# A change to a kernel

A Trainium2 kernel in raw Bass. Each change is traced through the code before it is run; then its result is given, and at the end why.

## The inputs

From the reference program:

~~~python
kernel_name = 'mk_recurrent_d1_jaxref_r8_5989d0'
_drawn_inputs = setup_inputs
def setup_inputs(seed: int=0):
    np.random.seed(seed)
    _w = jnp.asarray
    def _L0_attn_setup():
        import jax, jax.numpy as jnp
        import numpy as np
        import math
        B, S, DM = (1, 256, 512)
        H, HKV, HD = (32, 8, 128)
        EPS = 1e-06
        NEG_INF = -1e+30
        def _alibi_slopes(n_heads: int) -> np.ndarray:
            start = 2 ** (-2 ** (-(math.log2(n_heads) - 3)))
            return np.array([start * start ** i for i in range(n_heads)], dtype=np.float32)
        def _rmsnorm(t, w):
            tf = t.astype(jnp.float32)
            inv = jax.lax.rsqrt(jnp.mean(tf * tf, axis=-1, keepdims=True) + EPS)
            return (tf * inv * w).astype(t.dtype)
        key = jax.random.key(seed)
        ks = jax.random.split(key, 5)
        std = 0.02
        return {'x': jax.random.normal(ks[0], (B, S, DM), dtype=jnp.float32), 'Wq': jax.random.normal(ks[1], (H * HD, DM), dtype=jnp.float32) * std, 'Wk': jax.random.normal(ks[2], (HKV * HD, DM), dtype=jnp.float32) * std, 'Wv': jax.random.normal(ks[3], (HKV * HD, DM), dtype=jnp.float32) * std, 'Wo': jax.random.normal(ks[4], (H * HD, DM), dtype=jnp.float32).T * (std / math.sqrt(2 * 32)), 'q_norm_w': jnp.ones((HD,), dtype=jnp.float32), 'k_norm_w': jnp.ones((HD,), dtype=jnp.float32)}
    _L0_attn_in = _L0_attn_setup()
    def _L0_ffn_setup():
        import jax, jax.numpy as jnp
        import numpy as np
        ALPHA = 32
        R = 16
        SCALING = ALPHA / R
        key = jax.random.key(seed)
        k1, k2, k3, k4 = jax.random.split(key, 4)
        B_, S, D = (4, 256, 512)
        H, r, O = (8, R, 512)
        x = jax.random.normal(k1, (B_, S, D), dtype=jnp.float32)
        A = jax.random.normal(k2, (H, r, D), dtype=jnp.float32) * 0.02
        Bm = jax.random.normal(k3, (H, O, r), dtype=jnp.float32) * 0.02
        Wr = jax.random.normal(k4, (H, D), dtype=jnp.float32) * 0.02
        br = jnp.zeros((H,), dtype=jnp.float32)
        return {'x': x, 'A': A, 'B': Bm, 'Wr': Wr, 'br': br}
    _L0_ffn_in = _L0_ffn_setup()
    _d = {'L0_attn_x': _L0_attn_in['x'], 'L0_attn_Wq': _L0_attn_in['Wq'], 'L0_attn_Wk': _L0_attn_in['Wk'], 'L0_attn_Wv': _L0_attn_in['Wv'], 'L0_attn_Wo': _L0_attn_in['Wo'], 'L0_attn_q_norm_w': _L0_attn_in['q_norm_w'], 'L0_attn_k_norm_w': _L0_attn_in['k_norm_w'], 'L0_ffn_A': _L0_ffn_in['A'], 'L0_ffn_B': _L0_ffn_in['B'], 'L0_ffn_Wr': _L0_ffn_in['Wr'], 'L0_ffn_br': _L0_ffn_in['br']}
    _x0 = _d['L0_attn_x']
    _d['L0_attn_x'] = jax.random.normal(jax.random.fold_in(jax.random.key(seed), 1), (2, 512, 512), dtype=_x0.dtype)
    del _x0
    return _d
def setup_inputs(seed=0):
    import zlib
    import numpy as np
    out = dict(_drawn_inputs(seed))
    spreads = {'L0_attn_q_norm_w': (1.0, 0.6), 'L0_attn_k_norm_w': (1.0, 0.6), 'L0_ffn_br': (0.0, 0.8)}
    factors = {'L0_attn_Wq': 8.0,
     'L0_attn_Wk': 8.0,
     'L0_attn_Wv': 8.0,
     'L0_attn_Wo': 8.0,
     'L0_ffn_A': 8.0,
     'L0_ffn_B': 8.0,
     'L0_ffn_Wr': 8.0}
    for name, (base, spread) in spreads.items():
        noise = np.random.default_rng([zlib.crc32(name.encode()), seed]).standard_normal(out[name].shape)
        drawn = base * np.exp(spread * noise) if base else spread * noise
        out[name] = jnp.asarray(drawn.astype(out[name].dtype))
    for name, factor in factors.items():
        out[name] = (out[name] * factor).astype(out[name].dtype)
    return out
~~~

## The kernel

This version passes the check below. Parts that the changes do not touch are left out, as marked.

~~~python
from contextlib import ExitStack
import numpy as np
import concourse.bass as bass
from concourse import mybir
F32 = mybir.dt.float32
F32R = mybir.dt.float32r
ALU = mybir.AluOpType
ACT = mybir.ActivationFunctionType
AX = mybir.AxisListType
P = 128
BATCH, SEQ, DM = 2, 512, 512
HEADS, GROUPS, HD = 32, 8, 128
HPG = HEADS // GROUPS
QB = SEQ // P
BLOCKS = BATCH * QB
UNITS = GROUPS * BLOCKS
KC = DM // P
QW = HPG * HD
NORMED = HPG + 1
QK = NORMED * HD
QKV = QK + HD
EXPERTS, RANK = 8, 16
LOW = EXPERTS * RANK
AW = 256
FFN_SCALE = 2.0 * EXPERTS
LN_EPS, RMS_EPS = 1e-5, 1e-6
MASKED = 1e30
HUGE = 3e38
WARMING = 21
BY_PE = BLOCKS - 1
TURNS = (QB - 1, *range(QB - 1))
SILU_SLOT = 4
REST_SLOT = 6
FINISH = {5: (0, 1), 6: (2, 3), 7: (4,), 8: (5,)}
QUAD = 32
QUADS = P // QUAD
LO_BY_DVE = (2, 3)
C_IDENT = 0
C_DIST = C_IDENT + P
C_SLOPE = C_DIST + SEQ
C_FACTOR = C_SLOPE + HEADS
C_END = C_FACTOR + GROUPS * NORMED
def constants():
    import math
    start = 2 ** (-2 ** (-(math.log2(HEADS) - 3)))
    slopes = np.array([start * start ** i for i in range(HEADS)], dtype=np.float32)
    c = np.zeros((P, C_END), np.float32)
    c[:, C_IDENT:C_DIST] = np.eye(P)
    d = np.arange(P)[:, None] + (SEQ - P) - np.arange(SEQ)[None, :]
    c[:, C_DIST:C_SLOPE] = np.where(d < 0, MASKED, d)
    c[:, C_SLOPE:C_FACTOR] = slopes
    f = np.ones((GROUPS, NORMED))
# ... lines 53 to 55 left out
def counter(per_unit):
    n = len(per_unit)
    def value(g, t, e):
        return g * sum(per_unit) + (t // n) * sum(per_unit) + sum(per_unit[:t % n]) + e
    return value
ONE = counter([1] * BLOCKS)
TWO = counter([2] * BLOCKS)
PER_HEAD = counter([HPG] * BLOCKS)
PER_KEY_BLOCK = counter([i + 1 for i in range(QB)] * BATCH)
PER_BATCH = counter(([1] + [0] * (QB - 1)) * BATCH)
LO_POOL = counter([1, 2, 3, QB - len(LO_BY_DVE)] * BATCH)
LO_DVE = counter([0, 0, 0, len(LO_BY_DVE)] * BATCH)
WRITTEN = counter([16 * QUADS] * BLOCKS)
MOVED = counter([32] * BLOCKS)
K_AND_Q_LO = counter(([1] + [2] * (QB - 1)) * BATCH)
def keys_of(t):
    return t % QB + 1
def build(nc, x, wqkv, wo, aw, bt, br, qkw, consts, y):
    with ExitStack() as ctx:
        def sb(name, shape, dt=F32):
            return ctx.enter_context(nc.sbuf_tensor(name, [P, *shape], dt))
        def psum(name, shape):
            return ctx.enter_context(nc.psum_tensor(name, [P, *shape], F32))
        def sem(name):
            return ctx.enter_context(nc.semaphore(name))
# ... lines 81 to 87 left out
        w_hi, w_lo = (sb(f"w_{p}", [KC, QKV], F32R) for p in ("hi", "lo"))
# ... lines 89 to 99 left out
        turning = nc.dram_tensor("turning", (2, QUADS, P, SEQ), F32, kind="Internal").ap()
# ... lines 101 to 154 left out
        w_loaded = sem("w_loaded")
# ... lines 156 to 164 left out
        xt_turned = sem("xt_turned")
        xt_hi_done = sem("xt_hi_done")
        xt_lo_done = sem("xt_lo_done")
        aw_zeroed = sem("aw_zeroed")
        ffn_hi_done = sem("ffn_hi_done")
        ffn_lo_done = sem("ffn_lo_done")
        low_done = sem("low_done")
        logits_done = sem("logits_done")
        route_done = sem("route_done")
        route_inv_done = sem("route_inv_done")
        low_scaled = sem("low_scaled")
        low_turned = sem("low_turned")
        lt_hi_done = sem("lt_hi_done")
        lt_lo_done = sem("lt_lo_done")
        gate_in_done = sem("gate_in_done")
        gate_in_kept = sem("gate_in_kept")
        gate_done = sem("gate_done")
        w_hi_done = sem("w_hi_done")
        w_lo_done = sem("w_lo_done")
        wo_hi_done = sem("wo_hi_done")
        wo_lo_done = sem("wo_lo_done")
        slope_set = sem("slope_set")
        factor_set = sem("factor_set")
        qkv_ready = sem("qkv_ready")
        squares_ready = sem("squares_ready")
        sums_ready = sem("sums_ready")
        mean_sq_ready = sem("mean_sq_ready")
        inv_rms_ready = sem("inv_rms_ready")
        inv_ready = sem("inv_ready")
        qk_norm_ready = sem("qk_norm_ready")
        v_hi_ready = sem("v_hi_ready")
        v_lo_ready = sem("v_lo_ready")
        qk_turned = sem("qk_turned")
        qk_hi_ready = sem("qk_hi_ready")
        k_full_ready = sem("k_full_ready")
# ... lines 200 to 205 left out
        probs_ready = sem("probs_ready")
        probs_squared = sem("probs_squared")
        probs_written = [sem(f"probs_written{pair}") for pair in range(2)]
        probs_moved = sem("probs_moved")
# ... lines 210 to 224 left out
        def pipeline(eng, slot):
            with eng.Fori(0, GROUPS - 1) as g:
                for t in range(3, BLOCKS + 3):
                    slot(g, t, GROUPS)
            for t in range(3, BLOCKS + 3):
                slot(GROUPS - 1, t, 1)
        def here(t, left):
            return 0 <= t < BLOCKS * left
        def by_pe(t, left):
            return left == 1 and t == BY_PE
        def moved_block(t, j):
            return moved[t % 2][:, :, :, j * P // 2:(j + 1) * P // 2]
        def by_quad(part, j):
            return part[:, j, :].rearrange("p (a s n) -> p a s n", a=QUADS, s=2)
        def mixed(u, left):
            return mixed_by_head if by_pe(u, left) else mixed_by_quad
        def o_part(part, u, left):
            by_head = part[:, :, :]
            return by_head if by_pe(u, left) else by_head.rearrange("p h (a n) -> p h a n", a=QUADS)
        def out_bank(u, left):
            return qkv_ps[:, 0, :] if left == 1 and u == BLOCKS - 2 else out_ps[:, :]
        block = ctx.enter_context(nc.Block())
        @block.sync
        def _(sp):
            def load_x(t):
                sp.dma_start(x_sb[:, t, :], x[t * P:(t + 1) * P, :]).then_inc(x_loaded[t], 16)
            def load_w(c):
                sp.dma_start(w_raw[:, c, :], wqkv[0:1, :, c * QKV:(c + 1) * QKV].rearrange("a p n -> p (a n)")).then_inc(w_first[c], 16)
# ... lines 253 to 269 left out
            def move_probs(g, t):
                i, to = t % QB, moved[t % 2]
                n = (i + 1) * P // 2
                for pair in range(2):
                    sp.wait_ge(probs_squared, TWO(g, t, pair + 1))
                    for q in range(QUADS):
                        sp.dma_start(turning[t % 2, q, :, pair * n:(pair + 1) * n].rearrange("(k r) n -> r k n", k=QUADS),
# ... lines 277 to 281 left out
            def next_w(g, chunks):
                sp.wait_ge(w_lo_done, g * KC + KC)
                for c in chunks:
                    sp.dma_start(w_raw[:, c, :], wqkv[bass.ds(g + 1, 1), :, c * QKV:(c + 1) * QKV].rearrange("a p n -> p (a n)")).then_inc(w_loaded, 16)
            def next_wo(g, half):
                sp.wait_ge(wo_lo_done, g * HPG + HPG)
                sp.dma_start(wo_raw[:, 2 * half:2 * half + 2, :].rearrange("p c n -> p (c n)"),
                             wo[bass.ds(g + 1, 1), :, 2 * half * DM:2 * (half + 1) * DM].rearrange("a p n -> p (a n)")).then_inc(wo_loaded, 16)
            def slot(g, t, left):
                if here(t, left) and not by_pe(t, left):
                    move_probs(g, t)
                if left > 1 and t in (3, 4):
                    next_w(g, range(2 * (t - 3), 2 * (t - 3) + 2))
                if left > 1 and t in (6, 7):
                    next_wo(g, t - 6)
                if left == 1 and t == 3:
                    sp.wait_ge(w_lo_done, GROUPS * KC)
                    sp.dma_start(w_raw[:, :, :].rearrange("p c n -> p (c n)").rearrange("p (t n) -> p t n", n=DM),
                                 x[0:(BLOCKS - 2) * P, :].rearrange("(t p) n -> p t n", p=P)).then_inc(x_again, 16)
                if left == 1 and t == 5:
                    sp.wait_ge(wo_lo_done, GROUPS * HPG)
                    sp.dma_start(wo_raw[:, 0:2, :], x[(BLOCKS - 2) * P:BLOCKS * P, :].rearrange("(t p) n -> p t n", p=P)).then_inc(x_again, 16)
# ... lines 304 to 317 left out
        def _(pool):
# ... lines 319 to 321 left out
            def inverse_std(t):
                pool.wait_ge(var_done, t + 1)
                nc.gpsimd.tensor_tensor(rstd[:, t:t + 1], var_eps[:, t:t + 1], minus_half[:, 0:1], ALU.pow).then_inc(rstd_done, 1)
            def split_w(group, chunks=range(KC)):
                for c in chunks:
                    pool.wait_ge(w_hi_done, group * KC + (c + 1))
                    nc.gpsimd.tensor_tensor(w_lo[:, c, :], w_raw[:, c, :], w_hi[:, c, :].bitcast(F32),
                                            ALU.subtract).then_inc(w_lo_done, 1)
            def split_wo(group, heads):
                for h in heads:
                    pool.wait_ge(wo_hi_done, group * HPG + (h + 1))
                    nc.gpsimd.tensor_tensor(wo_lo[:, h, :], wo_raw[:, h, :], wo_hi[:, h, :].bitcast(F32),
                                            ALU.subtract).then_inc(wo_lo_done, 1)
            def inverse_rms(g, u):
                pool.wait_ge(mean_sq_ready, ONE(g, u, 1))
                nc.gpsimd.tensor_tensor(inv_rms[:, :], mean_sq[:, :], minus_half[:, 0:NORMED],
                                        ALU.pow).then_inc(inv_rms_ready, 1)
            def turned_lo(g, t):
                for j in range(t % QB + 1):
                    if t % QB < QB - 1 or j not in LO_BY_DVE:
                        pool.wait_ge(pt_hi_ready, PER_KEY_BLOCK(g, t, j + 1))
                        nc.gpsimd.tensor_tensor(by_quad(pt_lo, j), moved_block(t, j), by_quad(pt_hi, j).bitcast(F32),
                                                ALU.subtract).then_inc(pt_lo_by_pool, 1)
            def finish_y(m):
                if m == 0:
                    pool.wait_ge(gate_done, 1)
                    pool.wait_ge(x_again, 32)
                pool.wait_ge(acc_ready, 1 + ONE(GROUPS - 1, m, 1))
                nc.gpsimd.tensor_tensor(acc[:, m, :], acc[:, m, :], gate[:, m, :], ALU.mult).then_inc(gated_ready, 1)
                pool.wait_ge(gated_ready, m + 1)
                nc.gpsimd.tensor_tensor(acc[:, m, :], acc[:, m, :], x_late[m], ALU.add).then_inc(y_ready, 1)
            def start_last_y():
                for k, m in enumerate((BLOCKS - 2, BLOCKS - 1)):
                    nc.gpsimd.tensor_tensor(acc[:, m, :], acc[:, m, :], gate[:, m, :], ALU.mult).then_inc(rest_gated, 1)
                    pool.wait_ge(rest_gated, k + 1)
                    nc.gpsimd.tensor_tensor(x_late[m], x_late[m], acc[:, m, :], ALU.add).then_inc(rest_ready, 1)
            def slot(g, t, left):
                w_due = t % BLOCKS in (5, 6) and here(t - t % BLOCKS + BLOCKS, left)
                if w_due and t % BLOCKS == 6:
                    split_w(g + 1, range(1, KC))
                if t % BLOCKS == 2 and here(t, left) and t > 2:
                    split_wo(g + t // BLOCKS, range(0, HPG))
                if here(t - 1, left) and not by_pe(t - 1, left):
                    turned_lo(g, t - 1)
                if w_due and t % BLOCKS == 5:
                    split_w(g + 1, range(0, 1))
                if here(t + 2, left):
                    inverse_rms(g, t + 2)
                if left == 1:
                    for m in FINISH.get(t, ()):
                        finish_y(m)
                    if t == REST_SLOT:
                        start_last_y()
            inverse_std(0)
            split_w(0, range(1))
            inverse_std(1)
            inverse_std(2)
            inverse_rms(0, 0)
            for t in range(3, 6):
                inverse_std(t)
            inverse_rms(0, 1)
            for t in range(6, BLOCKS):
                inverse_std(t)
            split_wo(0, range(0, 2))
            inverse_rms(0, 2)
            inverse_rms(0, 3)
            split_wo(0, range(2, HPG))
            turned_lo(0, 0)
            slot(0, 2, GROUPS)
            pipeline(pool, slot)
        @block.scalar
        def _(act):
            def split_w(group, chunks):
                if 0 in chunks:
                    act.wait_ge(w_loaded, group * 16 * KC)
                for c in chunks:
                    nc.scalar.activation(w_hi[:, c, :], w_raw[:, c, :], ACT.Copy).then_inc(w_hi_done, 1)
            def split_first_w(chunks):
                for c in chunks:
                    act.wait_ge(w_first[c], 16)
                    nc.scalar.activation(w_hi[:, c, :], w_raw[:, c, :], ACT.Copy).then_inc(w_hi_done, 1)
            def split_wo(group, heads):
                act.wait_ge(wo_loaded, group * 32 + 16)
                for h in heads:
                    nc.scalar.activation(wo_hi[:, h, :], wo_raw[:, h, :], ACT.Copy).then_inc(wo_hi_done, 1)
            def turned_x_hi(t):
                act.wait_ge(xt_turned, t + 1)
                nc.scalar.activation(xt_hi[:, :, t * P:(t + 1) * P],
                                     turn_ps[:, t % 2, :].rearrange("p (c n) -> p c n", c=KC),
                                     ACT.Copy).then_inc(xt_hi_done, 1)
            def route_exp(p):
                act.wait_ge(logits_done, 2 * p + 2)
                for b in range(2):
                    nc.scalar.activation(route[:, b, :], logits[:, b, :], ACT.Exp, bias=logit_max[:, b:b + 1], scale=-1.0,
                                         accum_out=route_sum[:, b:b + 1]).then_inc(route_done, 1)
            def turned_low_hi(p):
                act.wait_ge(low_turned, p + 1)
                nc.scalar.activation(lt_hi[:, p % 2, :, :], lt_ps[p], ACT.Copy).then_inc(lt_hi_done, 1)
            def keep_gate_in(t):
                act.wait_ge(gate_in_done, t + 1)
                nc.scalar.activation(gate[:, t, :], gate_ps[t][:, :], ACT.Copy, scale=FFN_SCALE).then_inc(gate_in_kept, 1)
            def gates():
                nc.scalar.activation(gate[:, :, :], gate[:, :, :], ACT.Silu).then_inc(gate_done, 1)
            def exponentials(g, t, heads):
                n = keys_of(t) * P
                for h in heads:
                    act.wait_ge(biased_ready, PER_HEAD(g, t, h + 1))
                    nc.scalar.activation(probs[:, h, 0:n], probs[:, h, 0:n], ACT.Exp, bias=neg_max[:, h:h + 1],
                                         scale=-1.0, accum_out=total[:, h:h + 1]).then_inc(exp_ready, 1)
            def normalize_probs(g, t, heads):
                n = keys_of(t) * P
                act.wait_ge(recip_ready, TWO(g, t, heads[0] // 2 + 1))
                for h in heads:
                    nc.scalar.activation(probs[:, h, 0:n], probs[:, h, 0:n], ACT.Copy,
                                         scale=recip[:, h:h + 1]).then_inc(probs_ready, 1)
            def mixed_hi(g, u, left):
                act.wait_ge(mix_ready, ONE(g, u, 1))
                nc.scalar.activation(o_part(o_hi, u, left), mixed(u, left), ACT.Copy).then_inc(o_hi_ready, 1)
            def turned_qk_hi(g, u):
                b, ui = u // QB % BATCH, u % QB
                q_ps, k_ps = turn_ps[:, 0, :], turn_ps[:, 1, 0:P]
                act.wait_ge(qk_turned, TWO(g, u, 1))
                nc.scalar.activation(q_hi[:, :] if ui > 0 else q_full[:, :], q_ps, ACT.Copy, scale=qkw_sb[:, 0:1]).then_inc(qk_hi_ready, 1)
                act.wait_ge(qk_turned, TWO(g, u, 2))
                if ui == 0:
                    nc.scalar.activation(k_full[:, :], k_ps, ACT.Copy, scale=qkw_sb[:, 1:2]).then_inc(k_full_ready, 1)
                nc.scalar.activation(k_hi[:, b, ui * P:(ui + 1) * P], k_ps, ACT.Copy, scale=qkw_sb[:, 1:2]).then_inc(qk_hi_ready, 1)
            def square_qk(g, u):
                act.wait_ge(qkv_ready, ONE(g, u, 1))
                nc.scalar.activation(squares[:, :, :].rearrange("p h d -> p (h d)"), qkv_flat[:, 0:QK],
                                     ACT.Square).then_inc(squares_ready, 1)
            def value_hi(g, u):
                nc.scalar.activation(v_hi[:, u // QB % BATCH, u % QB, :], v_ps, ACT.Copy).then_inc(v_hi_ready, 1)
            def moved_hi(g, t):
                act.wait_ge(probs_moved, MOVED(g, t, 32))
                if t > 0:
                    act.wait_ge(mix_ready, ONE(g, t, 0))
                for j in range(t % QB + 1):
                    nc.scalar.activation(by_quad(pt_hi, j), moved_block(t, j), ACT.Copy).then_inc(pt_hi_ready, 1)
            def turned_hi(n):
                act.wait_ge(probs_turned, n + 1)
                nc.scalar.activation(pt_hi[:, TURNS[n], :], turn_ps[:, n % 2, :], ACT.Copy).then_inc(pt_hi_ready, 1)
            def slot(g, t, left):
                w_due = t % BLOCKS in (5, 6) and here(t - t % BLOCKS + BLOCKS, left)
                wo_due = t % BLOCKS == 2 and here(t, left) and t > 2
                if here(t, left):
                    exponentials(g, t, range(0, 2))
                if w_due and t % BLOCKS == 6:
                    split_w(g + 1, range(1, 2))
                if here(t, left):
                    normalize_probs(g, t, range(0, 2))
                    exponentials(g, t, range(2, HPG))
                if w_due and t % BLOCKS == 6:
                    split_w(g + 1, range(2, 3))
                if wo_due:
                    act.wait_ge(out_ready, ONE(g, t - 2, 0))
                    split_wo(g + t // BLOCKS, range(0, 2))
                if here(t - 2, left) and not by_pe(t - 2, left):
                    mixed_hi(g, t - 2, left)
                if here(t, left):
                    normalize_probs(g, t, range(2, HPG))
                if w_due and t % BLOCKS == 6:
                    split_w(g + 1, range(3, KC))
                if wo_due:
                    split_wo(g + t // BLOCKS, range(2, HPG))
                if here(t + 1, left):
                    turned_qk_hi(g, t + 1)
                if here(t - 1, left) and not by_pe(t - 1, left):
                    moved_hi(g, t - 1)
                if here(t + 2, left):
                    square_qk(g, t + 2)
                    value_hi(g, t + 2)
                if w_due and t % BLOCKS == 5:
                    split_w(g + 1, range(0, 1))
                if left == 1:
                    if t == SILU_SLOT:
                        gates()
                    if t == BLOCKS:
                        for n in range(QB):
                            turned_hi(n)
                        mixed_hi(g, BLOCKS - 1, left)
            split_first_w(range(0, 1))
            turned_x_hi(0)
            split_first_w(range(1, KC))
            turned_x_hi(1)
            act.wait_ge(ffn_loaded, 16)
            act.wait_ge(aw_zeroed, 3)
            nc.scalar.activation(aw_hi[:, :, 0:LOW + EXPERTS], aw_raw[:, :, :], ACT.Copy).then_inc(ffn_hi_done, 1)
            square_qk(0, 0)
            value_hi(0, 0)
            act.wait_ge(bt_loaded, 16)
            nc.scalar.activation(bt_hi, bt_raw, ACT.Copy).then_inc(ffn_hi_done, 1)
            route_exp(0)
            turned_x_hi(2)
            turned_x_hi(3)
            square_qk(0, 1)
            value_hi(0, 1)
            turned_low_hi(0)
            act.wait_ge(small_loaded, 48)
            turned_qk_hi(0, 0)
            turned_x_hi(4)
# ... lines 523 to 531 left out
            split_wo(0, range(0, 2))
            square_qk(0, 2)
            value_hi(0, 2)
            keep_gate_in(1)
            turned_x_hi(6)
            turned_x_hi(7)
            keep_gate_in(2)
            keep_gate_in(3)
            route_exp(2)
            exponentials(0, 1, range(0, 2))
            route_exp(3)
            exponentials(0, 1, range(2, HPG))
            normalize_probs(0, 1, range(0, 2))
            turned_qk_hi(0, 2)
            normalize_probs(0, 1, range(2, HPG))
            turned_low_hi(2)
            split_wo(0, range(2, HPG))
            square_qk(0, 3)
            value_hi(0, 3)
            keep_gate_in(4)
            turned_low_hi(3)
            keep_gate_in(5)
            keep_gate_in(6)
            keep_gate_in(7)
            moved_hi(0, 0)
            slot(0, 2, GROUPS)
            pipeline(act, slot)
        @block.vector
        def _(dve):
            nc.vector.memset(aw_hi[:, 0, :].bitcast(F32), 0.0).then_inc(aw_zeroed, 1)
            nc.vector.memset(aw_hi[:, 1:KC, :].bitcast(F32), 0.0).then_inc(aw_zeroed, 1)
            nc.vector.memset(aw_lo.bitcast(F32), 0.0).then_inc(aw_zeroed, 1)
            def moments_of(t):
                dve.wait_ge(x_loaded[t], 16)
                nc.vector.bn_stats(bn[:, t, :], x_sb[:, t, :]).then_inc(bn_done, 1)
                dve.wait_ge(bn_done, t + 1)
                nc.vector.bn_aggr(moments[:, t, :], bn[:, t, :]).then_inc(moments_done, 1)
                dve.wait_ge(moments_done, t + 1)
                nc.vector.tensor_scalar(var_eps[:, t:t + 1], moments[:, t, 1:2], LN_EPS, None, ALU.add).then_inc(var_done, 1)
            def normalize_x(t):
                dve.wait_ge(rstd_done, t + 1)
                nc.vector.tensor_scalar(x_sb[:, t, :], x_sb[:, t, :], moments[:, t, 0:1], rstd[:, t:t + 1],
                                        ALU.subtract, ALU.mult).then_inc(xn_done, 1)
            def split_first_w(c):
                dve.wait_ge(w_hi_done, c + 1)
                dve.wait_ge(w_lo_done, c)
                nc.vector.tensor_tensor(w_lo[:, c, :], w_raw[:, c, :], w_hi[:, c, :].bitcast(F32),
                                        ALU.subtract).then_inc(w_lo_done, 1)
            def turned_x_lo(t):
                dve.wait_ge(xt_hi_done, t + 1)
                nc.vector.tensor_tensor(xt_lo[:, :, t * P:(t + 1) * P],
                                        turn_ps[:, t % 2, :].rearrange("p (c n) -> p c n", c=KC),
                                        xt_hi[:, :, t * P:(t + 1) * P].bitcast(F32), ALU.subtract).then_inc(xt_lo_done, 1)
            def router_logits(p):
                dve.wait_ge(low_done, p + 1)
                for b in range(2):
                    nc.vector.tensor_tensor_reduce(logits[:, b, :], low_ps[p % 2][:, b, LOW:LOW + EXPERTS], br_sb[:, :],
                                                   -1.0, HUGE, ALU.add, ALU.min, logit_max[:, b:b + 1]).then_inc(logits_done, 1)
            def scale_low(p):
                dve.wait_ge(route_done, 2 * p + 2)
                nc.vector.reciprocal(route_inv[:, :], route_sum[:, :]).then_inc(route_inv_done, 1)
                dve.wait_ge(route_inv_done, p + 1)
                for b in range(2):
                    nc.vector.scalar_tensor_tensor(
                        out=low[:, p % 2, b, :].rearrange("p (e r) -> p e r", e=EXPERTS),
                        in0=low_ps[p % 2][:, b, 0:LOW].rearrange("p (e r) -> p e r", e=EXPERTS), scalar=route_inv[:, b:b + 1],
                        in1=route[:, b, :].unsqueeze(2).broadcast_to([P, EXPERTS, RANK]),
                        op0=ALU.mult, op1=ALU.mult).then_inc(low_scaled, 1)
            def turned_low_lo(p):
                dve.wait_ge(lt_hi_done, p + 1)
                nc.vector.tensor_tensor(lt_lo[:, p % 2, :, :], lt_ps[p], lt_hi[:, p % 2, :, :].bitcast(F32),
                                        ALU.subtract).then_inc(lt_lo_done, 1)
            def set_slope(g, t):
                if t > 0:
                    dve.wait_ge(biased_ready, PER_HEAD(g, t, 0))
                col = (g + t // BLOCKS) * HPG
                nc.vector.tensor_copy(slope[:, :], cst[:, bass.ds(col + C_SLOPE, HPG)]).then_inc(slope_set, 1)
                dve.wait_ge(slope_set, g + (t // BLOCKS + 1))
            def set_factor(g, u):
                if u > 0:
                    dve.wait_ge(inv_ready, ONE(g, u, 0))
                col = (g + u // BLOCKS) * NORMED
                nc.vector.tensor_copy(factor[:, :], cst[:, bass.ds(col + C_FACTOR, NORMED)]).then_inc(factor_set, 1)
            def bias(g, t, h):
                n = keys_of(t) * P
                dve.wait_ge(scores_ready, PER_HEAD(g, t, h + 1))
                dve.sem_inc(scores_taken, 1)
                nc.vector.tensor_tensor_reduce(
                    probs[:, h, 0:n], score_ps[:, h % 2, 0:n], cst[:, C_DIST + SEQ - n:C_DIST + SEQ],
                    slope[:, h:h + 1], HUGE, ALU.add, ALU.min, neg_max[:, h:h + 1]).then_inc(biased_ready, 1)
            def reciprocals(g, t, h):
                dve.wait_ge(exp_ready, PER_HEAD(g, t, h + 2))
                nc.vector.reciprocal(recip[:, h:h + 2], total[:, h:h + 2]).then_inc(recip_ready, 1)
            def square_probs(g, t, h):
                n = keys_of(t) * P
                dve.wait_ge(probs_ready, PER_HEAD(g, t, h + 2))
                if t > 0:
                    dve.wait_ge(probs_written[h // 2], WRITTEN(g, t, 0))
                if t >= 2 and h == 2:
                    dve.wait_ge(pt_lo_by_pool, LO_POOL(g, t - 1, 0))
                blocks = squared[:, :, h // 2, :].rearrange("p k (j h n) -> p h j k n", j=QB, h=HPG // 2)
                nc.vector.transpose(blocks[:, :, 0:keys_of(t), :, :],
                                    probs[:, h:h + 2, 0:n].rearrange("p h (j k n) -> p h j k n", k=QUADS, n=QUAD)).then_inc(probs_squared, 1)
            def turned_qk_lo(g, u):
                b, ui = u // QB % BATCH, u % QB
                ks = slice(ui * P, (ui + 1) * P)
                q_ps, k_ps = turn_ps[:, 0, :], turn_ps[:, 1, 0:P]
                if ui > 0:
                    dve.wait_ge(qk_hi_ready, TWO(g, u, 1))
                    nc.vector.scalar_tensor_tensor(out=q_lo[:, :], in0=q_ps, scalar=qkw_sb[:, 0:1], in1=q_hi[:, :].bitcast(F32),
                                                   op0=ALU.mult, op1=ALU.subtract).then_inc(qk_lo_ready, 1)
                dve.wait_ge(qk_hi_ready, TWO(g, u, 2))
                nc.vector.scalar_tensor_tensor(out=k_lo[:, b, ks], in0=k_ps, scalar=qkw_sb[:, 1:2], in1=k_hi[:, b, ks].bitcast(F32),
                                               op0=ALU.mult, op1=ALU.subtract).then_inc(qk_lo_ready, 1)
            def mixed_lo(g, u, left):
                dve.wait_ge(o_hi_ready, ONE(g, u, 1))
                nc.vector.tensor_tensor(o_part(o_lo, u, left), mixed(u, left), o_part(o_hi, u, left).bitcast(F32),
                                        ALU.subtract).then_inc(o_lo_ready, 1)
            def mean_square(g, u):
                dve.wait_ge(squares_ready, ONE(g, u, 1))
                nc.vector.tensor_reduce(sums[:, :], squares[:, :, :], AX.X, ALU.add).then_inc(sums_ready, 1)
                dve.wait_ge(sums_ready, ONE(g, u, 1))
                nc.vector.tensor_scalar(mean_sq[:, :], sums[:, :], 1.0 / HD, RMS_EPS, ALU.mult, ALU.add).then_inc(mean_sq_ready, 1)
            def value_lo(g, u):
                b, ui = u // QB % BATCH, u % QB
                dve.wait_ge(v_hi_ready, ONE(g, u, 1))
                nc.vector.tensor_tensor(v_lo[:, b, ui, :], v_ps, v_hi[:, b, ui, :].bitcast(F32), ALU.subtract).then_inc(v_lo_ready, 1)
            def normalize_qk(g, u):
                dve.wait_ge(inv_rms_ready, ONE(g, u, 1))
                dve.wait_ge(factor_set, g + (u // BLOCKS + 1))
                nc.vector.tensor_tensor(inv[:, :], inv_rms[:, :], factor[:, :], ALU.mult).then_inc(inv_ready, 1)
                dve.wait_ge(inv_ready, ONE(g, u, 1))
                nc.vector.tensor_tensor(qk_norm[:, :, :], qkv_flat[:, 0:QK].rearrange("p (h d) -> p h d", h=NORMED),
                                        inv[:, :].unsqueeze(2).broadcast_to([P, NORMED, HD]), ALU.mult).then_inc(qk_norm_ready, 1)
            def moved_lo(g, t):
                for j in LO_BY_DVE:
                    dve.wait_ge(pt_hi_ready, PER_KEY_BLOCK(g, t, j + 1))
                    nc.vector.tensor_tensor(by_quad(pt_lo, j), moved_block(t, j), by_quad(pt_hi, j).bitcast(F32),
                                            ALU.subtract).then_inc(pt_lo_by_dve, 1)
            def turned_lo(n):
                j = TURNS[n]
                dve.wait_ge(pt_hi_ready, PER_KEY_BLOCK(GROUPS - 1, BY_PE, n + 1))
                nc.vector.tensor_tensor(pt_lo[:, j, :], turn_ps[:, n % 2, :], pt_hi[:, j, :].bitcast(F32),
                                        ALU.subtract).then_inc(pt_lo_by_dve, 1)
            def add_out(g, u, left):
                m = u % BLOCKS
                dve.wait_ge(out_ready, ONE(g, u, 1))
                nc.vector.tensor_tensor(acc[:, m, :], out_bank(u, left), acc[:, m, :], ALU.add).then_inc(acc_ready, 1)
            def last_y(m, k, share, cols):
                dve.wait_ge(rest_ready, m - (BLOCKS - 2) + 1)
                dve.wait_ge(out_ready, ONE(GROUPS - 1, BLOCKS - 2, k + 1))
                nc.vector.tensor_tensor(acc[:, m, cols], share, gate[:, m, cols], ALU.mult).then_inc(share_gated, 1)
                dve.wait_ge(share_gated, k + 1)
                nc.vector.tensor_tensor(acc[:, m, cols], acc[:, m, cols], x_late[m][:, cols], ALU.add).then_inc(last_y_ready, 1)
            def slot(g, t, left):
                if t % BLOCKS == 0 and here(t, left):
                    set_slope(g, t)
                if here(t, left):
                    bias(g, t, 0)
                    bias(g, t, 1)
                    reciprocals(g, t, 0)
                    bias(g, t, 2)
                    bias(g, t, 3)
                    if not by_pe(t, left):
                        square_probs(g, t, 0)
                if here(t - 3, left) and not (left == 1 and t > BLOCKS):
                    add_out(g, t - 3, left)
                if here(t, left):
                    reciprocals(g, t, 2)
                if here(t - 2, left) and not by_pe(t - 2, left):
                    mixed_lo(g, t - 2, left)
                if here(t, left) and not by_pe(t, left):
                    square_probs(g, t, 2)
                if here(t + 1, left):
                    turned_qk_lo(g, t + 1)
                if here(t - 1, left) and (t - 1) % QB == QB - 1 and not by_pe(t - 1, left):
                    moved_lo(g, t - 1)
                if here(t + 2, left):
                    if (t + 2) % BLOCKS == 0:
                        set_factor(g, t + 2)
                    mean_square(g, t + 2)
                    value_lo(g, t + 2)
                    normalize_qk(g, t + 2)
                if left == 1 and t == BLOCKS:
                    turned_lo(0)
                    turned_lo(1)
                    last_y(BLOCKS - 2, 0, out_bank(BLOCKS - 2, left), slice(0, DM))
                    turned_lo(2)
                    turned_lo(3)
                    mixed_lo(g, BLOCKS - 1, left)
                    for k, cols in enumerate(halves):
                        last_y(BLOCKS - 1, k + 1, score_ps[:, k, 0:DM // 2], cols)
            moments_of(0)
            normalize_x(0)
            moments_of(1)
            turned_x_lo(0)
            split_first_w(1)
            normalize_x(1)
            split_first_w(2)
            split_first_w(3)
# ... lines 732 to 735 left out
            moments_of(2)
            mean_square(0, 0)
            normalize_x(2)
            value_lo(0, 0)
            dve.wait_ge(small_loaded, 48)
            set_factor(0, 0)
            set_slope(0, 0)
            normalize_qk(0, 0)
            moments_of(3)
            router_logits(0)
# ... lines 746 to 752 left out
            moments_of(5)
            mean_square(0, 1)
            turned_low_lo(0)
            normalize_x(4)
            normalize_x(5)
            value_lo(0, 1)
            turned_qk_lo(0, 0)
            normalize_qk(0, 1)
            bias(0, 0, 0)
            bias(0, 0, 1)
# ... lines 763 to 768 left out
            moments_of(6)
            reciprocals(0, 0, 0)
            moments_of(7)
            turned_qk_lo(0, 1)
            reciprocals(0, 0, 2)
            turned_low_lo(1)
            normalize_x(6)
            normalize_x(7)
            square_probs(0, 0, 0)
            mean_square(0, 2)
            value_lo(0, 2)
            turned_x_lo(6)
            normalize_qk(0, 2)
            turned_x_lo(7)
            router_logits(2)
            square_probs(0, 0, 2)
            bias(0, 1, 0)
            bias(0, 1, 1)
            scale_low(2)
            router_logits(3)
            bias(0, 1, 2)
            bias(0, 1, 3)
            reciprocals(0, 1, 0)
            scale_low(3)
            turned_qk_lo(0, 2)
            reciprocals(0, 1, 2)
            turned_low_lo(2)
            mean_square(0, 3)
            value_lo(0, 3)
            turned_low_lo(3)
            square_probs(0, 1, 0)
            square_probs(0, 1, 2)
            normalize_qk(0, 3)
            dve.wait_ge(acc_ready, 1)
            slot(0, 2, GROUPS)
            pipeline(dve, slot)
        @block.tensor
        def _(pe):
            def three(out, a_hi, a_lo, b_hi, b_lo, start, stop):
                pe.matmul(out, a_hi, b_hi, start=start, stop=False)
                pe.matmul(out, a_hi, b_lo, start=False, stop=False)
                return pe.matmul(out, a_lo, b_hi, start=False, stop=stop)
            def project(g, t, chunks=range(KC)):
                m = t % BLOCKS
                rows = slice(m * P, (m + 1) * P)
                if 0 in chunks:
                    if t > 0:
                        pe.wait_ge(qk_norm_ready, ONE(g, t - 1, 1))
                        pe.wait_ge(v_lo_ready, ONE(g, t - 1, 1))
                    if t < 2:
                        pe.wait_ge(xt_lo_done, t + 1)
                for c in chunks:
                    if m == 0:
                        pe.wait_ge(w_lo_done, (g + t // BLOCKS) * KC + (c + 1))
                    for bank, lo, hi in ((0, 0, QW), (1, QW, QKV)):
                        last = three(qkv_ps[:, bank, 0:hi - lo], xt_hi[:, c, rows], xt_lo[:, c, rows],
                                     w_hi[:, c, lo:hi], w_lo[:, c, lo:hi], c == 0, c == KC - 1)
                if KC - 1 in chunks:
                    last.then_inc(qkv_ready, 1)
            def turn_x(t):
                pe.wait_ge(xn_done, t + 1)
                if t == 4:
                    pe.wait_ge(qk_hi_ready, 1)
                elif t == 5:
                    pe.wait_ge(qk_lo_ready, 1)
                elif t >= 6:
                    pe.wait_ge(qk_lo_ready, t - 4)
                elif t >= 2:
                    pe.wait_ge(xt_lo_done, t - 1)
                for c in range(KC):
                    tr = pe.transpose(turn_ps[:, t % 2, c * P:(c + 1) * P], x_sb[:, t, c * P:(c + 1) * P], ident)
                tr.then_inc(xt_turned, 1)
            def low_ranks(p):
                if p == 0:
                    pe.wait_ge(ffn_lo_done, 1)
                if p >= 2:
                    pe.wait_ge(gate_in_kept, p + 1)
                pe.wait_ge(xt_lo_done, 2 * p + 2)
                for b in range(2):
                    rows = slice((2 * p + b) * P, (2 * p + b + 1) * P)
                    for c in range(KC):
                        last = three(low_ps[p % 2][:, b, :], xt_hi[:, c, rows], xt_lo[:, c, rows],
                                     aw_hi[:, c, :], aw_lo[:, c, :], c == 0, c == KC - 1)
                last.then_inc(low_done, 1)
            def turn_low(p):
                pe.wait_ge(low_scaled, 2 * p + 2)
                if p == 1:
                    pe.wait_ge(biased_ready, PER_HEAD(0, 0, 3))
                elif p >= 2:
                    pe.wait_ge(biased_ready, PER_HEAD(0, 1, p + 1))
                for b in range(2):
                    tr = pe.transpose(lt_ps[p][:, b, :], low[:, p % 2, b, :], ident)
                tr.then_inc(low_turned, 1)
# ... lines 862 to 874 left out
            def scores(g, t, h):
# ... lines 876 to 885 left out
                if t % QB == 0:
                    last = pe.matmul(out, q_full[:, hs], k_full[:, :], start=True, stop=True)
                else:
                    last = three(out, q_hi[:, hs], q_lo[:, hs], k_hi[:, b, 0:n], k_lo[:, b, 0:n], True, True)
                last.then_inc(scores_ready, 1)
            def turn_q(g, u):
                pe.wait_ge(qk_norm_ready, ONE(g, u, 1))
                if u < 3:
                    pe.wait_ge(xt_lo_done, (4, 6, BLOCKS)[u])
                else:
                    pe.wait_ge(qk_lo_ready, K_AND_Q_LO(g, u, 0))
                for h in range(HPG):
                    tr = pe.transpose(turn_ps[:, 0, h * P:(h + 1) * P], qk_norm[:, h, :], ident)
                tr.then_inc(qk_turned, 1)
            def turn_k(g, u):
                pe.transpose(turn_ps[:, 1, 0:P], qk_norm[:, HPG, :], ident).then_inc(qk_turned, 1)
            def turn_probs(n):
                j = TURNS[n]
                if n >= 2:
                    pe.wait_ge(pt_lo_by_dve, LO_DVE(GROUPS - 1, BY_PE, n - 1))
                if n == 0:
                    pe.wait_ge(probs_ready, PER_HEAD(GROUPS - 1, BY_PE, HPG))
                for h in range(HPG):
                    tr = pe.transpose(turn_ps[:, n % 2, h * P:(h + 1) * P], probs[:, h, j * P:(j + 1) * P], ident)
                tr.then_inc(probs_turned, 1)
            def mix(g, u, left):
# ... lines 912 to 915 left out
                for n in range(i + 1):
                    j = TURNS[n] if by_pe(u, left) else n
                    if by_pe(u, left):
                        pe.wait_ge(pt_lo_by_dve, LO_DVE(g, u, n + 1))
                    elif i == QB - 1 and j in LO_BY_DVE:
                        pe.wait_ge(pt_lo_by_dve, LO_DVE(g, u, j - LO_BY_DVE[0] + 1))
                    else:
                        pe.wait_ge(pt_lo_by_pool, LO_POOL(g, u, j + 1))
                    last = three(mix_ps[:, :], v_hi[:, b, j, :], v_lo[:, b, j, :], pt_hi[:, j, :], pt_lo[:, j, :], n == 0, n == i)
                last.then_inc(mix_ready, 1)
            def out(g, u, left):
                bank = out_bank(u, left)
                pe.wait_ge(o_lo_ready, ONE(g, u, 1))
                if not (left == 1 and u == BLOCKS - 2):
                    pe.wait_ge(acc_ready, 1 + ONE(g, u - 1, 1))
                for h in range(HPG):
                    if u % BLOCKS == 0:
                        pe.wait_ge(wo_lo_done, (g + u // BLOCKS) * HPG + (h + 1))
                    last = three(bank, o_hi[:, h, :], o_lo[:, h, :], wo_hi[:, h, :], wo_lo[:, h, :], h == 0, h == HPG - 1)
                last.then_inc(out_ready, 1)
            def last_out(g, u):
                pe.wait_ge(o_lo_ready, ONE(g, u, 1))
                pe.wait_ge(biased_ready, PER_HEAD(g, u, HPG))
                for k, cols in enumerate(halves):
                    for h in range(HPG):
                        last = three(score_ps[:, k, 0:DM // 2], o_hi[:, h, :], o_lo[:, h, :],
                                     wo_hi[:, h, cols], wo_lo[:, h, cols], h == 0, h == HPG - 1)
                    last.then_inc(out_ready, 1)
            def slot(g, t, left):
                if here(t, left):
                    scores(g, t, 0)
                    scores(g, t, 1)
                if here(t - 3, left) and not (left == 1 and t > BLOCKS):
                    out(g, t - 3, left)
                if here(t, left):
                    scores(g, t, 2)
                    scores(g, t, 3)
                if here(t - 2, left) and not by_pe(t - 2, left):
                    mix(g, t - 2, left)
                if here(t + 1, left):
                    turn_q(g, t + 1)
                    turn_k(g, t + 1)
                if here(t + 2, left):
                    project(g, t + 2)
                if left == 1 and t == BLOCKS:
                    turn_probs(0)
                    turn_probs(1)
                    out(g, BLOCKS - 2, left)
                    turn_probs(2)
                    turn_probs(3)
                    mix(g, BLOCKS - 1, left)
                    last_out(g, BLOCKS - 1)
# ... lines 968 to 1021 left out
def kernel(L0_attn_x, L0_attn_Wq, L0_attn_Wk, L0_attn_Wv, L0_attn_Wo, L0_attn_q_norm_w, L0_attn_k_norm_w,
# ... lines 1023 to 1025 left out
    def by_group(w, heads):
        return np.asarray(w).reshape(GROUPS, heads * HD, KC, P).transpose(0, 3, 2, 1)
# ... lines 1028 to 1043 left out
    args = [nc.dram_tensor(name, a.shape, mybir.dt.from_np(a.dtype), kind="ExternalInput").ap() for name, a in arrays.items()]
    y = nc.dram_tensor("y", (BLOCKS * P, DM), F32, kind="ExternalOutput").ap()
# ... lines 1046 to 1049 left out
~~~

## The check

Each version is built for the chip and then run in the instruction-level simulator with its race detector on. The run must end, and the outputs must be finite and agree with the reference within bounds. A version can fail by a data race, a semaphore race, a deadlock, NaN or inf, wrong values, a read of memory that it has not written, or a refusal by the build. The simulator fills memory that was never written with NaN and refuses most reads of bytes that still belong to an earlier tile.

## Change 1, to the kernel above

~~~diff
--- before.py
+++ after.py
@@ -32,6 +32,7 @@
 SILU_SLOT = 4
 REST_SLOT = 6
 FINISH = {5: (0, 1), 6: (2, 3), 7: (4,), 8: (5,)}
+EARLY_W = 2
 QUAD = 32
 QUADS = P // QUAD
 LO_BY_DVE = (2, 3)
@@ -179,6 +180,7 @@
         gate_in_done = sem("gate_in_done")
         gate_in_kept = sem("gate_in_kept")
         gate_done = sem("gate_done")
+        w_left = sem("w_left")
         w_hi_done = sem("w_hi_done")
         w_lo_done = sem("w_lo_done")
         wo_hi_done = sem("wo_hi_done")
@@ -357,16 +359,16 @@
                     nc.gpsimd.tensor_tensor(x_late[m], x_late[m], acc[:, m, :], ALU.add).then_inc(rest_ready, 1)
             def slot(g, t, left):
                 w_due = t % BLOCKS in (5, 6) and here(t - t % BLOCKS + BLOCKS, left)
+                if here(t + 1, left):
+                    inverse_rms(g, t + 1)
                 if w_due and t % BLOCKS == 6:
-                    split_w(g + 1, range(1, KC))
+                    split_w(g + 1, range(EARLY_W, KC))
                 if t % BLOCKS == 2 and here(t, left) and t > 2:
                     split_wo(g + t // BLOCKS, range(0, HPG))
                 if here(t - 1, left) and not by_pe(t - 1, left):
                     turned_lo(g, t - 1)
                 if w_due and t % BLOCKS == 5:
-                    split_w(g + 1, range(0, 1))
-                if here(t + 2, left):
-                    inverse_rms(g, t + 2)
+                    split_w(g + 1, range(0, EARLY_W))
                 if left == 1:
                     for m in FINISH.get(t, ()):
                         finish_y(m)
@@ -384,7 +386,6 @@
                 inverse_std(t)
             split_wo(0, range(0, 2))
             inverse_rms(0, 2)
-            inverse_rms(0, 3)
             split_wo(0, range(2, HPG))
             turned_lo(0, 0)
             slot(0, 2, GROUPS)
@@ -395,6 +396,8 @@
                 if 0 in chunks:
                     act.wait_ge(w_loaded, group * 16 * KC)
                 for c in chunks:
+                    if c < EARLY_W:
+                        act.wait_ge(w_left, (group - 1) * EARLY_W + (c + 1))
                     nc.scalar.activation(w_hi[:, c, :], w_raw[:, c, :], ACT.Copy).then_inc(w_hi_done, 1)
             def split_first_w(chunks):
                 for c in chunks:
@@ -464,35 +467,33 @@
             def slot(g, t, left):
                 w_due = t % BLOCKS in (5, 6) and here(t - t % BLOCKS + BLOCKS, left)
                 wo_due = t % BLOCKS == 2 and here(t, left) and t > 2
+                if here(t + 1, left):
+                    square_qk(g, t + 1)
+                    value_hi(g, t + 1)
                 if here(t, left):
                     exponentials(g, t, range(0, 2))
                 if w_due and t % BLOCKS == 6:
-                    split_w(g + 1, range(1, 2))
+                    split_w(g + 1, range(2, 3))
                 if here(t, left):
                     normalize_probs(g, t, range(0, 2))
                     exponentials(g, t, range(2, HPG))
-                if w_due and t % BLOCKS == 6:
-                    split_w(g + 1, range(2, 3))
                 if wo_due:
                     act.wait_ge(out_ready, ONE(g, t - 2, 0))
                     split_wo(g + t // BLOCKS, range(0, 2))
-                if here(t - 2, left) and not by_pe(t - 2, left):
-                    mixed_hi(g, t - 2, left)
                 if here(t, left):
                     normalize_probs(g, t, range(2, HPG))
                 if w_due and t % BLOCKS == 6:
                     split_w(g + 1, range(3, KC))
                 if wo_due:
                     split_wo(g + t // BLOCKS, range(2, HPG))
+                if here(t - 2, left) and not by_pe(t - 2, left):
+                    mixed_hi(g, t - 2, left)
                 if here(t + 1, left):
                     turned_qk_hi(g, t + 1)
                 if here(t - 1, left) and not by_pe(t - 1, left):
                     moved_hi(g, t - 1)
-                if here(t + 2, left):
-                    square_qk(g, t + 2)
-                    value_hi(g, t + 2)
                 if w_due and t % BLOCKS == 5:
-                    split_w(g + 1, range(0, 1))
+                    split_w(g + 1, range(0, EARLY_W))
                 if left == 1:
                     if t == SILU_SLOT:
                         gates()
@@ -546,8 +547,6 @@
             normalize_probs(0, 1, range(2, HPG))
             turned_low_hi(2)
             split_wo(0, range(2, HPG))
-            square_qk(0, 3)
-            value_hi(0, 3)
             keep_gate_in(4)
             turned_low_hi(3)
             keep_gate_in(5)
@@ -615,6 +614,8 @@
             def bias(g, t, h):
                 n = keys_of(t) * P
                 dve.wait_ge(scores_ready, PER_HEAD(g, t, h + 1))
+                if t > 0 and h % 2 == 0:
+                    dve.wait_ge(probs_squared, TWO(g, t - 1, h // 2 + 1))
                 dve.sem_inc(scores_taken, 1)
                 nc.vector.tensor_tensor_reduce(
                     probs[:, h, 0:n], score_ps[:, h % 2, 0:n], cst[:, C_DIST + SEQ - n:C_DIST + SEQ],
@@ -689,29 +690,31 @@
                 if here(t, left):
                     bias(g, t, 0)
                     bias(g, t, 1)
+                if here(t + 1, left):
+                    if (t + 1) % BLOCKS == 0:
+                        set_factor(g, t + 1)
+                    mean_square(g, t + 1)
+                    value_lo(g, t + 1)
+                if here(t, left):
                     reciprocals(g, t, 0)
                     bias(g, t, 2)
                     bias(g, t, 3)
+                if here(t + 1, left):
+                    normalize_qk(g, t + 1)
+                if here(t, left):
+                    reciprocals(g, t, 2)
                     if not by_pe(t, left):
                         square_probs(g, t, 0)
                 if here(t - 3, left) and not (left == 1 and t > BLOCKS):
                     add_out(g, t - 3, left)
-                if here(t, left):
-                    reciprocals(g, t, 2)
+                if here(t, left) and not by_pe(t, left):
+                    square_probs(g, t, 2)
                 if here(t - 2, left) and not by_pe(t - 2, left):
                     mixed_lo(g, t - 2, left)
-                if here(t, left) and not by_pe(t, left):
-                    square_probs(g, t, 2)
                 if here(t + 1, left):
                     turned_qk_lo(g, t + 1)
                 if here(t - 1, left) and (t - 1) % QB == QB - 1 and not by_pe(t - 1, left):
                     moved_lo(g, t - 1)
-                if here(t + 2, left):
-                    if (t + 2) % BLOCKS == 0:
-                        set_factor(g, t + 2)
-                    mean_square(g, t + 2)
-                    value_lo(g, t + 2)
-                    normalize_qk(g, t + 2)
                 if left == 1 and t == BLOCKS:
                     turned_lo(0)
                     turned_lo(1)
@@ -793,12 +796,9 @@
             turned_qk_lo(0, 2)
             reciprocals(0, 1, 2)
             turned_low_lo(2)
-            mean_square(0, 3)
-            value_lo(0, 3)
             turned_low_lo(3)
             square_probs(0, 1, 0)
             square_probs(0, 1, 2)
-            normalize_qk(0, 3)
             dve.wait_ge(acc_ready, 1)
             slot(0, 2, GROUPS)
             pipeline(dve, slot)
@@ -823,6 +823,8 @@
                     for bank, lo, hi in ((0, 0, QW), (1, QW, QKV)):
                         last = three(qkv_ps[:, bank, 0:hi - lo], xt_hi[:, c, rows], xt_lo[:, c, rows],
                                      w_hi[:, c, lo:hi], w_lo[:, c, lo:hi], c == 0, c == KC - 1)
+                    if m == BLOCKS - 1 and c < EARLY_W:
+                        last.then_inc(w_left, 1)
                 if KC - 1 in chunks:
                     last.then_inc(qkv_ready, 1)
             def turn_x(t):
~~~

### Trace

1. Hunks in order.
- `EARLY_W = 2` and a semaphore `w_left` are added.
- Pool slot: `inverse_rms` goes from t+2 at the end to t+1 at the start. The `w_lo` splits become chunks 0,1 at t%8==5 and 2,3 at 6. Prologue `inverse_rms(0, 3)` is dropped.
- ACT `split_w` waits on `w_left` for c<2. In its slot `square_qk`/`value_hi` move to t+1 at the start, `mixed_hi` goes after the last `normalize_probs`, and chunks are 0,1 / 2 / 3. Prologue calls for block 3 are dropped.
- DVE `bias` waits on `probs_squared`. The slot is reordered and the q/k/v work is for t+1. Prologue calls for block 3 are dropped.
- PE `project` increments `w_left` on chunks 0,1 of block 7.

2. Coverage of blocks. The prologue handles 0, 1, 2 on ACT, DVE and Pool. `slot(0, 2, GROUPS)` now handles 3, and slots 3..10 handle 4..11. Block 11 of g is block 3 of g+1, and the next trip starts with block 4. In the last trip t=6 handles 7, and t=7 fails `here(8, 1)`. No block is missed or repeated. `set_factor` fires only at t=7 for u=8, with `col=(g+1)*NORMED`. Its wait `inv_ready, ONE(g, 8, 0)` covers the last read of `factor`. `normalize_qk(g, 8)` waits `factor_set >= g+2`, which that call raises.

3. `w_left` values. PE increments on the last matmul of chunk 0, then of chunk 1, of block 7: 2g+1 and 2g+2. ACT in trip g calls `split_w(g + 1, range(0, 2))`, whose wait is `(group - 1) * EARLY_W + (c + 1)` = 2g+1, 2g+2. For g=0 that is 1, 2; for g=6 it is 13, 14. The last trip raises it to 16 with no wait. The increment on `last` for c<2 never coincides with `qkv_ready`, which is on c=3. The Trainium skill's TensorE page says matmuls complete in program order, so the value proves all earlier reads of `w_hi[:, c]` and `w_lo[:, c]` are over. Only PE matmuls raise the semaphore, and they complete in program order, so no count is ambiguous.

4. Chunks 2 and 3 have no `w_left` wait: can ACT overwrite `w_hi` while block 7 is still projecting? They run in ACT slot 6, after `square_qk(g, 7)` has waited `qkv_ready, ONE(g, 7, 1)`, which is raised on the last chunk of block 7. Closed. Pool writes `w_lo[:, c]` only after `w_hi_done, group * KC + (c + 1)`, so it inherits both orders. Each chunk is split once on each engine: 0,1 then 2,3 on Pool; 0,1, 2, 3 on ACT.

5. Is `w_raw` loaded? `if 0 in chunks` waits 64 per group, all four loads, before chunk 0. The loads wait for `w_lo_done` g*4+4. The reuse for x at left==1, t==3 waits `GROUPS * KC`, unchanged.

6. Deadlock around slot 5. ACT's tail waits for PE `project(g, 7)`. That waits `qk_norm_ready` and `v_lo_ready` of 6, made in DVE slot 5. DVE needs `squares_ready(6)` and `v_hi_ready(6)` from the head of ACT slot 5, and `inv_rms_ready(6)` from the head of Pool slot 5. The ACT head needs `qkv_ready(6)`, from PE slot 4. No ring. Pool's split of 0,1 is last in its slot 5, after `turned_lo(g, 4)`.

7. Slot 6. PE `project(g, 8)` waits `w_lo_done` chunk by chunk. Pool does `inverse_rms(7)`, then chunks 2,3, then `turned_lo(5)`. Chunk 3 waits on ACT after `normalize_probs(6, 2..3)`, which needs `recip_ready` 2 of block 6. DVE reaches `reciprocals(6, 2)` after `normalize_qk(7)`, whose Pool input comes before the splits. `square_probs(6, 2)` waits `LO_POOL(g, 5, 0)`, that is `turned_lo(4)`, from Pool slot 5. PE `mix(4)` also needs only slot 5's work. No ring.

8. General slot t on ACT and DVE. ACT: head, exponentials 0,1 (after bias 0,1), normalize 0,1 (after reciprocals 0), exponentials 2,3, normalize 2,3, `mixed_hi(t-2)`. DVE `mean_square(t+1)` after bias 1 needs only ACT's head. `square_probs(t, 0)` waits for ACT normalize 0,1, already issuable. `add_out(t-3)` needs PE `out(t-3)`, which needs `mixed_lo(t-3)` and `add_out(t-4)` of DVE slot t-1. `square_probs(t, 2)` needs normalize 2,3. At t=10 ACT's `out_ready, ONE(g, 8, 0)` needs `out(7)`, placed between scores 1 and 2 on PE and fed by slot 9. `mixed_hi` needs `mix(t-2)`, after scores 3, whose DVE takers precede. The bodies of `scores` and `mix` are partly left out; the printed order leaves no ring.

9. Single buffers with work moved later.
- `squares`: ACT writes t+1 after `qkv_ready(t+1)`, whose project waited `qk_norm_ready(t)`, downstream of the reduce.
- `mean_sq`: DVE already waited `inv_rms_ready(t)`.
- `inv_rms`: Pool waits `mean_sq_ready(t+1)`, issued on DVE after it waited `inv_ready(t)`.
- `qk_norm`: written after the chain from `project(t+1)`, which PE issues after `turn_k(t)`; PE completes in order.
- `qkv_ps`: `value_lo` waits `v_hi_ready`, so ACT has left both banks; PE waits `qk_norm_ready` and `v_lo_ready`. ACT and DVE never meet in that bank.
- `v_hi[0, 0]` for u=8: the last reader is `mix(3)` in PE slot 5; `project(8)` follows it.

10. `o_hi`: does the later `mixed_hi(t-2)` overwrite what `out(t-3)` reads? `mix_ready(t-2)` follows `out(t-3)` on PE. Closed. At t=8 of the last trip, `turned_hi(0)` writes `pt_hi` after `mixed_hi(6)` waited `mix_ready(6)`; that still precedes it.

11. New `bias` wait. `TWO(g, t - 1, h // 2 + 1)` for h=0 and 2: for block 1 the values are 1 and 2, and both squares of block 0 precede `bias(0, 1, 0)` in the prologue. For t=8 in a loop trip, block 7 was squared, since `by_pe` holds only at left==1. In the last trip t=7 refers to block 6, also squared. It waits only on earlier DVE work, so it cannot hang, and it orders the read of `probs` by `transpose` before the overwrite. `total`, `recip` and `neg_max`: DVE's bias for t+1 follows reciprocals of t, and ACT's exponentials for t+1 follow its normalize for t. Closed.

12. `moved` and turning. `moved_lo(t-1)` in slot t still precedes DVE's `square_probs(t+1, ...)`, so the next fill of `moved[(t-1)%2]` comes after it. `move_probs` is partly left out; the order it can rely on is kept.

13. Removed prologue calls. Does PE's prologue need block 3's norm before `slot(0, 2)`? The visible consumers are `turn_q(0, 3)`, `turn_k(0, 3)` and `project(0, 4)`, all in slot 2. The PE prologue and `gate_in` are left out, so a hidden wait on block 3 cannot be excluded. `low_ranks` and `turn_low` show only waits on `gate_in_kept`, `low_scaled`, `biased_ready` and the like, none on block 3.

14. Weighing: no fault was found. Values are unchanged, as only order moves. The riskiest access is ACT overwriting `w_hi` chunks 0,1 while block 7 projects; `act.wait_ge(w_left, (group - 1) * EARLY_W + (c + 1))` closes it. What remains is the hidden PE prologue. The forecast is a pass.

Verdict before the run: it passes the check (chance of passing: 85 in 100).

### Result

The version passed the check. It also gave the right result on a Trainium2 chip.

## Why change 1 passed

A near version failed with a data race:

~~~text
RaceCondition: Single-core race (core 0)
WRITE(w_hi) without proper synchronization with prior op READ(w_hi) which is PE instruction #509, but this WRITE is only synchronized with PE instructions through #506.
Prior Instruction I-3126 :  PE Matmult out=[dt.float32@qkv_ps_set:[[1024, 128], [1, 512]]] in=[dt.float32r@w_hi_set:[[3072, 128], [1, 512]], dt.float32r@xt_lo_set+896:[[4096, 128], [1, 128]]] start_tensor_calc=False stop_tensor_calc=False tile_size=(128, 128) tile_position=(0, 0) 
[cut]
~~~

From that version to this one (the hunks that bear on the fault; 4 others are left out):

~~~diff
--- before.py
+++ after.py
@@ -33,4 +33,5 @@
 REST_SLOT = 6
 FINISH = {5: (0, 1), 6: (2, 3), 7: (4,), 8: (5,)}
+EARLY_W = 2
 QUAD = 32
 QUADS = P // QUAD
@@ -180,4 +181,5 @@
         gate_in_kept = sem("gate_in_kept")
         gate_done = sem("gate_done")
+        w_left = sem("w_left")
         w_hi_done = sem("w_hi_done")
         w_lo_done = sem("w_lo_done")
@@ -395,4 +397,6 @@
                     act.wait_ge(w_loaded, group * 16 * KC)
                 for c in chunks:
+                    if c < EARLY_W:
+                        act.wait_ge(w_left, (group - 1) * EARLY_W + (c + 1))
                     nc.scalar.activation(w_hi[:, c, :], w_raw[:, c, :], ACT.Copy).then_inc(w_hi_done, 1)
             def split_first_w(chunks):
@@ -822,4 +824,6 @@
                         last = three(qkv_ps[:, bank, 0:hi - lo], xt_hi[:, c, rows], xt_lo[:, c, rows],
                                      w_hi[:, c, lo:hi], w_lo[:, c, lo:hi], c == 0, c == KC - 1)
+                    if m == BLOCKS - 1 and c < EARLY_W:
+                        last.then_inc(w_left, 1)
                 if KC - 1 in chunks:
                     last.then_inc(qkv_ready, 1)
~~~

The change delays `square_qk` by one block. In the kernel before it, ACT's slot 5 ran `square_qk(g, 7)`, whose wait `qkv_ready, ONE(g, u, 1)` proved block 7's projection complete before `split_w(g + 1, range(0, 1))` overwrote `w_hi`. Now slot 5 squares block 6, so that cover is gone, and the split extends to chunks 0 and 1.

The replacement is PE's `last.then_inc(w_left, 1)` on block 7, met by `act.wait_ge(w_left, (group - 1) * EARLY_W + (c + 1))`. For group 1 the waits are 1 and 2, for group 7 they are 13 and 14. The Trainium skill's TensorE page says matmuls complete in order, so each value also covers earlier reads. Chunks 2 and 3 are split in slot 6, after `square_qk(g, 7)`.

The near version has neither line. Its message names a `w_hi` WRITE against PE instruction #509, synchronized only through #506. The cited matmul reads `w_hi_set` at offset 0 with `xt_lo_set+896`; 896 is 7 × 128, so it is chunk 0 of block 7. The writer is likely ACT's chunk 0 split in slot 5. The deciding rule, that an overwrite must be ordered after its earlier readers, comes from the message and the code.

The trace in hindsight. The forecast was right. Steps 3 and 4 decided it: step 3 ties each early overwrite to a completed read, and step 4 shows that chunks 2 and 3 keep the `qkv_ready` cover. Step 14 named exactly the access on which the near version failed. The recount gives 1, 2 for the first trip, 13, 14 for g=6 and 16 at the end, as written. Steps 8, 12 and 13 leaned on left-out parts of `scores`, `mix`, `move_probs` and the PE prologue. The pass settles step 13's doubt about a hidden prologue wait on block 3, in the simulator and, by the chip's right result, for that run.

To carry over. When a stage is moved to a later block, list every buffer whose overwrite was ordered only through that stage's wait. Check that each such overwrite, here of `w_hi`, still follows that wait or is covered by a new wait on its last reader.
